# A change to a kernel

A Trainium2 kernel in raw Bass. Each change is traced through the code before it is run; then its result is given, and at the end why.

## The inputs

From the reference program:

~~~python
kernel_name = 'mk_gnn_ffn_d4_gnn_r32_7aec33'
~~~

The reference program's inputs, by name, type and shape:

~~~text
x: float32 [3125, 256]
src: int32 [53125]
dst: int32 [53125]
edge_attr_3: float32 [53125, 3]
edge_weight: float32 [53125]
L0_gnn_W_neigh: float32 [256, 256]
L0_gnn_W_self: float32 [256, 256]
L0_gnn_b_self: float32 [256]
L0_ffn_attention_mask: float32 [8, 1, 1, 128]
L0_ffn_wr: float32 [256, 1]
L0_ffn_br: float32 [1]
L0_ffn_w1: float32 [256, 1024]
L0_ffn_b1: float32 [1024]
L0_ffn_w2: float32 [1024, 256]
L0_ffn_b2: float32 [256]
L1_gnn_W: float32 [256, 256]
L1_gnn_a_src: float32 [8, 32]
L1_gnn_a_dst: float32 [8, 32]
L1_gnn_edge_W: float32 [256, 3]
L1_gnn_edge_b: float32 [256]
L1_gnn_bias: float32 [256]
L1_ffn_gate_w: float32 [256, 8]
L1_ffn_gate_b: float32 [8]
L1_ffn_w1: float32 [8, 256, 1024]
L1_ffn_b1: float32 [8, 1024]
L1_ffn_w2: float32 [8, 1024, 256]
L1_ffn_b2: float32 [8, 256]
L2_gnn_weight_l: float32 [256, 256]
L2_gnn_bias_l: float32 [256]
L2_gnn_weight_r: float32 [256, 256]
L2_gnn_bias_r: float32 [256]
L2_ffn_gamma: float32 [256]
L2_ffn_beta: float32 [256]
L2_ffn_Wr: float32 [256, 8]
L2_ffn_br: float32 [8]
L2_ffn_W1: float32 [8, 256, 512]
L2_ffn_b1: float32 [8, 512]
L2_ffn_W2: float32 [8, 512, 256]
L2_ffn_b2: float32 [8, 256]
L3_gnn_W1: float32 [256, 128]
L3_gnn_b1: float32 [128]
L3_gnn_W2: float32 [128, 256]
L3_gnn_b2: float32 [256]
L3_ffn_W1: float32 [256, 1024]
L3_ffn_b1: float32 [1024]
L3_ffn_Wg: float32 [1024, 8]
L3_ffn_bg: float32 [8]
L3_ffn_Wd: float32 [8, 1024, 256]
L3_ffn_bd: float32 [8, 256]
~~~

## The kernel

This version passes the check below. Parts that the changes do not touch are left out, as marked.

~~~python
import concourse.bass as bass
from concourse import mybir
from concourse.bass import ds
from contextlib import ExitStack
F32, I32, U32 = mybir.dt.float32, mybir.dt.int32, mybir.dt.uint32
ALU, ACT, AX = mybir.AluOpType, mybir.ActivationFunctionType, mybir.AxisListType
P = 128
NODES, D = 3125, 256
EDGES = 53125
NT = 26
ROWS = NT * P
FULL = NODES // P
# ... lines 13 to 19 left out
LN_FIRST = 12
LANES = 4
BF16 = mybir.dt.bfloat16
ST = 25
SRC = ST * P
# ... lines 25 to 32 left out
def tensors(nc, g, stack):
    def sb(name, shape, dt=F32):
        return stack.enter_context(nc.sbuf_tensor(g.tag + name, shape, dt))
    g.x = sb("x_nodes", [P, NT, D])
    g.xn = sb("xn_nodes", [P, NT, D])
# ... lines 38 to 49 left out
    g.eps = sb("eps", [P, 1])
    g.stats = sb("ln_stats", [P, NT, 6])
    g.mv = sb("ln_mean_var", [P, NT, 2])
    g.rstd = sb("ln_rstd", [P, NT])
    g.first_dst = sb("first_dst", [TC, 2])
    g.cell, g.repeats = sb("count_cell", [P, ET], I32), sb("repeats", [P, ET], BF16)
    g.counts = nc.dram_tensor("edge_counts", (SRC * CELLS, 1), BF16).ap()
# ... lines 57 to 62 stand in the diff
def load_graph(nc, g, a):
    with ExitStack() as stack:
        sem = lambda n: nc.alloc_semaphore(g.tag + n)
        x_cleared, idx_loaded = sem("x_cleared"), sem("idx_loaded")
        g.x_cuts = (0, 6, LN_FIRST, FULL)
# ... lines 68 to 72 left out
        first = stack.enter_context(nc.sbuf_tensor(g.tag + "pair_first", [1, ET // 2, 2], F32))
        of_pair = lambda v: v.rearrange("o (p k) -> o p k", k=2)[:, :, 0:1]
        block = stack.enter_context(nc.Block(g.tag + "load_graph"))
        @block.sync
        def _(sp):
            sp.dma_start(g.dstc[:, :], a.dst_cols).then_inc(idx_loaded, 16)
            sp.dma_start(g.srcc[:, 0:ET], a.src_cols).then_inc(idx_loaded, 16)
            sp.wait_ge(x_cleared, 1)
            for lo, hi, piece in zip(g.x_cuts, g.x_cuts[1:], g.x_in):
                sp.dma_start(g.x[:, lo:hi, :], a.x[lo * P:hi * P, :].rearrange("(t p) d -> p t d", p=P)).then_inc(piece, 16)
            sp.dma_start(g.x[0:REST, FULL, :], a.x[FULL * P:NODES, :]).then_inc(g.x_in[-1], 16)
# ... lines 84 to 114 left out
        def _(pe):
            pe.wait_ge(win, 2)
            pe.wait_ge(consts, 7)
            nc.tensor.matmul(g.ps[0][:, 0:ET], g.ones[0:1, :], first[0:1, :, :].rearrange("o p k -> o (p k)"), start=True, stop=True).then_inc(win_sum, 1)
# ... lines 119 to 138 left out
def layer_norm(nc, g, table, meanwhile=None, arrived=None):
    with ExitStack() as stack:
        sem = lambda n: nc.alloc_semaphore(g.tag + n)
        stat, aggr, root, inv, shifted, normed, scaled, stored = (sem("ln_" + n) for n in ("stat", "aggr", "root", "inv", "shifted", "normed", "scaled", "stored"))
        shift = stack.enter_context(nc.sbuf_tensor(g.tag + "ln_shift", [P, NT], F32))
        block = stack.enter_context(nc.Block(g.tag + "layer_norm"))
        halves, BY_ACT = ((0, LN_FIRST), (LN_FIRST, NT)), LN_FIRST + 4
        @block.vector
        def _(dve):
            def statistics(lo, hi):
# ... lines 149 to 170 left out
        def _(act):
            def rooted(h):
                lo, hi = halves[h]
                act.wait_ge(aggr, hi)
                nc.scalar.activation(g.rstd[:, lo:hi], g.mv[:, lo:hi, 1], ACT.Sqrt, bias=g.eps[:, 0:1]).then_inc(root, 1)
# ... lines 176 to 212 left out
def turn_sums(nc, g, name, chunks, den_t=None, den=None):
    with ExitStack() as stack:
        turned, back = nc.alloc_semaphore(g.tag + name + "_turned"), [nc.alloc_semaphore(g.tag + name + f"_back{k}") for k in range(2)]
        block = stack.enter_context(nc.Block(g.tag + name + "_turn_sums"))
# ... lines 217 to 228 left out
        def _(dve):
            for t in range(0, NT, 2):
                dve.wait_ge(turned, t + 1)
                last = nc.vector.tensor_copy(acc[:, t * W:(t + 1) * W], g.ps[t % 4][:, 0:W])
                if den is not None:
                    last = nc.vector.tensor_copy(den[:, t, :], g.ps[t % 4][:, W:W + HEADS])
                last.then_inc(back[0], 1)
            dve.wait_ge(back[0], NT // 2)
# ... lines 237 to 245 left out
def project(nc, g, name, weights, bias, width, stage, finish, chunks=2, meanwhile=None):
# ... lines 247 to 250 left out
        turned, lhs_ready, product, used = sem("_turned"), sem("_lhs_ready"), sem("_product"), sem("_used")
        rows = stack.enter_context(nc.sbuf_tensor(g.tag + name + "_rows", [P, 2, K, chunks * P], F32))
        lhs = stack.enter_context(nc.sbuf_tensor(g.tag + name + "_lhs", [P, 2, K * chunks * P], F32))
        block = stack.enter_context(nc.Block(g.tag + name))
# ... lines 255 to 260 left out
        def _(sp):
            if meanwhile is not None:
                meanwhile(sp)
        @block.gpsimd
        def _(pool):
            if any(who == "pool" for who, f in stage):
                with nc.gpsimd.Fori(0, NT // 2) as i:
                    for s in range(2):
                        staging(pool, "pool", 2 * i + s, s)
# ... lines 270 to 327 left out
def load_weights(nc, g, name, pairs):
    with ExitStack() as stack:
        loaded = nc.alloc_semaphore(g.tag + name + "_loaded")
        block = stack.enter_context(nc.Block(g.tag + name + "_load"))
        @block.sync
        def _(sp):
            for dst, src in pairs:
                sp.dma_start(dst, src).then_inc(loaded, 16)
            sp.wait_ge(loaded, 16 * len(pairs))
def loads(nc, g, name, pairs):
    loaded = nc.alloc_semaphore(g.tag + name + "_loaded")
# ... lines 339 to 349 left out
        for lo, hi, piece in zip(g.x_cuts, g.x_cuts[1:], g.x_in):
# ... lines 351 to 355 left out
        sb = lambda n, s: stack.enter_context(nc.sbuf_tensor(g.tag + n, s, F32))
        w_self, w_neigh, b_self, inv = sb("w_self", [P, 2, D]), sb("w_neigh", [P, 2, D]), sb("b_self", [1, D]), sb("inv_deg", [P, NT])
# ... lines 358 to 368 left out
        sb = lambda n, s, d=F32: stack.enter_context(nc.sbuf_tensor(g.tag + "sum_" + n, s, d))
# ... lines 370 to 372 left out
        cleared, negated, far, hot, summed, added, rows_in_, row_key, stored, step, last_seen, lined, spread, ones_cast = (sem(n) for n in (
            "cleared", "negated", "far", "hot", "tile_summed", "tile_added", "rows_in", "row_key", "stored", "step", "last_seen", "lined", "spread", "ones_cast"))
        matched, counted, turned, lifted, product, used, done = (sem(n) for n in (
            "matched", "counted", "turned", "lifted", "product", "used", "done"))
# ... lines 377 to 385 left out
        srcf, dstf, key, own, low, low_cell, high = (sb(n, [P, ET]) for n in ("srcf", "dstf", "key", "own", "low", "low_cell", "high"))
        high_i = sb("high_i", [P, ET], I32)
        xnt = g.acc[:, :, :].rearrange("p t d -> p (t d)").rearrange("p (c n) -> p c n", c=2)
        block = stack.enter_context(nc.Block(g.tag + "sum_edges"))
# ... lines 390 to 419 left out
        def _(pool):
            for t in range(ET):
                if t >= U:
                    pool.wait_ge(summed, (t - U) // 2 + 1)
                nc.gpsimd.indirect_dma_start(rows[:, t % U, :], None, table,
                                             bass.IndirectOffsetOnAxis(ap=g.srcc[:, t:t + 1].bitcast(U32), axis=0)).then_inc(gathered[t % U], 16)
# ... lines 426 to 448 left out
            def turn(n):
                if n >= 1:
                    pe.wait_ge(used, n)
                for c in range(2):
                    last = nc.tensor.transpose(g.ps[5][:, c * P:(c + 1) * P], g.xn[:, n, c * P:(c + 1) * P], g.ident[:, :])
                last.then_inc(turned, 1)
# ... lines 455 to 620 left out
def layer0_neighbours(nc, g, w_neigh, inv):
    with ExitStack() as stack:
        product, added = nc.alloc_semaphore(g.tag + "nb_product"), nc.alloc_semaphore(g.tag + "nb_added")
        block = stack.enter_context(nc.Block(g.tag + "neighbours"))
        @block.gpsimd
        def _(pool):
            place_weights(nc, g, pool, 0, SOON)
        @block.tensor
        def _(pe):
            for t in range(NT):
                if t >= 8:
                    pe.wait_ge(added, t - 7)
                for c in range(2):
                    last = nc.tensor.matmul(g.ps[t % 8][:, 0:D], g.acct[:, c, t * P:(t + 1) * P], w_neigh[:, c, :], start=(c == 0), stop=(c == 1))
                last.then_inc(product, 1)
        @block.vector
        def _(dve):
            for t in range(NT):
                dve.wait_ge(product, t + 1)
                nc.vector.scalar_tensor_tensor(out=g.x[:, t, :], in0=g.ps[t % 8][:, 0:D], scalar=inv[:, t:t + 1], in1=g.x[:, t, :],
                                               op0=ALU.mult, op1=ALU.add).then_inc(added, 1)
            dve.wait_ge(added, NT)
class NormTurn:
    def __init__(self, nc, g, name, stack, xnt):
        self.nc, self.g, self.xnt = nc, g, xnt
        self.stat, self.aggr, self.root, self.inv, self.shifted, self.by_act, self.by_dve, self.turned, self.placed = (nc.alloc_semaphore(g.tag + name + n) for n in (
            "_stat", "_aggr", "_root", "_inv", "_shifted", "_by_act", "_by_dve", "_turned", "_placed"))
        self.shift = stack.enter_context(nc.sbuf_tensor(g.tag + name + "_shift", [P, NT], F32))
        self.halves = ((0, LN_FIRST), (LN_FIRST, NT))
        self.bank = lambda t: g.ps[6 + t % 2][:, 0:D]
    def normed(self, eng, t):
        if t < LN_FIRST:
            eng.wait_ge(self.by_act, t + 1)
        else:
            eng.wait_ge(self.by_dve, t - LN_FIRST + 1)
    def turn(self, pe, t):
        self.normed(pe, t)
        if t >= 2:
            pe.wait_ge(self.placed, t - 1)
        for c in range(2):
            last = self.nc.tensor.transpose(self.bank(t)[:, c * P:(c + 1) * P], self.g.xn[:, t, c * P:(c + 1) * P], self.g.ident[:, :])
        last.then_inc(self.turned, 1)
    def turn_all(self, pe, lo, hi):
        for t in range(lo, hi):
            self.turn(pe, t)
        pe.wait_ge(self.placed, hi - 2)
    def scalar(self, act):
        nc, g = self.nc, self.g
        def rooted(h):
            lo, hi = self.halves[h]
            act.wait_ge(self.aggr, hi)
            nc.scalar.activation(g.rstd[:, lo:hi], g.mv[:, lo:hi, 1], ACT.Sqrt, bias=g.eps[:, 0:1]).then_inc(self.root, 1)
        rooted(0)
        act.wait_ge(self.shifted, 1)
        for t in range(LN_FIRST):
            nc.scalar.activation(g.xn[:, t, :], g.x[:, t, :], ACT.Identity, bias=self.shift[:, t:t + 1], scale=g.rstd[:, t:t + 1]).then_inc(self.by_act, 1)
        rooted(1)
    def vector(self, dve):
        nc, g = self.nc, self.g
        def statistics(lo, hi):
            for t in range(lo, hi):
                nc.vector.bn_stats(g.stats[:, t, :], g.x[:, t, :]).then_inc(self.stat, 1)
            dve.wait_ge(self.stat, hi)
            for t in range(lo, hi):
                nc.vector.bn_aggr(g.mv[:, t, :], g.stats[:, t, :]).then_inc(self.aggr, 1)
        statistics(0, LN_FIRST)
        dve.wait_ge(self.root, 1)
        nc.vector.reciprocal(g.rstd[:, 0:LN_FIRST], g.rstd[:, 0:LN_FIRST]).then_inc(self.inv, 1)
        dve.wait_ge(self.inv, 1)
        nc.vector.scalar_tensor_tensor(out=self.shift[:, 0:LN_FIRST], in0=g.mv[:, 0:LN_FIRST, 0], scalar=-1.0, in1=g.rstd[:, 0:LN_FIRST],
                                       op0=ALU.mult, op1=ALU.mult).then_inc(self.shifted, 1)
        statistics(LN_FIRST, NT)
        for t in range(4):
            self.place(dve, t)
        dve.wait_ge(self.root, 2)
        nc.vector.reciprocal(g.rstd[:, LN_FIRST:NT], g.rstd[:, LN_FIRST:NT]).then_inc(self.inv, 1)
        dve.wait_ge(self.inv, 2)
        for t in range(LN_FIRST, NT):
            nc.vector.tensor_scalar(g.xn[:, t, :], g.x[:, t, :], g.mv[:, t, 0:1], g.rstd[:, t:t + 1],
                                    ALU.subtract, ALU.mult).then_inc(self.by_dve, 1)
# ... lines 701 to 706 stand in the diff
H0 = 1024
NEG = -3.0e38
def layer0_ffn(nc, g, a, table):
    scratch = nc.dram_tensor("score_scratch", (ROWS,), F32).ap()
    with ExitStack() as stack:
        sb = lambda n, s: stack.enter_context(nc.sbuf_tensor(g.tag + n, s, F32))
        wr, br = sb("wr_rows", [P, D]), sb("br", [P, 1])
        w1, b1, w2, b2 = sb("l0_w1", [P, 2, H0]), sb("l0_b1", [P, H0 // P]), sb("l0_w2", [P, H0 // P, D]), sb("l0_b2", [P, D])
        scores, gate, srow, xnt = sb("scores", [P, NT]), sb("gate", [P, NT]), sb("score_row", [P, ROWS]), g.acct
        weights = [(wr[:, :], across(a.l0f_wr)), (br[:, :], across(a.l0f_br)), (w1[:, :, :], rows_in(a.l0f_w1)),
                   (b1[:, :], a.l0f_b1_cols), (w2[:, :, :], rows_in(a.l0f_w2)), (b2[:, :], a.l0f_b2.to_broadcast([P, D]))]
        G = 2 * P
        NF = H0 // P
        with ExitStack() as s2:
            sem = lambda n: nc.alloc_semaphore(g.tag + "mod_" + n)
            ranked, selected, hidden, active, summed, used, passed, biased, gated = (sem(n) for n in
# ... lines 723 to 725 left out
            before = s2.enter_context(nc.sbuf_tensor(g.tag + "before", [P, P], F32))
# ... lines 727 to 729 left out
            loaded, front = sem("loaded"), NormTurn(nc, g, "mod_front", s2, xnt)
# ... lines 731 to 741 left out
            def _(sp):
                for dst, src in weights:
                    sp.dma_start(dst, src).then_inc(loaded, 16)
                sp.wait_ge(copied, 1)
                sp.dma_start(scratch.rearrange("(t p) -> t p", p=P), score_rows[:, :]).then_inc(stored, 16)
                sp.wait_ge(stored, 16)
                sp.dma_start(srow[:, :], across(scratch)).then_inc(across_in, 16)
# ... lines 749 to 778 left out
            def _(act):
# ... lines 780 to 783 left out
                for i in range(0, ROWS // G):
                    w = min(G, NODES - i * G)
                    for f in range(NF):
# ... lines 787 to 789 left out
                        nc.scalar.activation(ht[:, f, 0:w], g.ps[f % 4][:, 0:w], ACT.Gelu_apprx_tanh,
                                             bias=b1[:, f:f + 1]).then_inc(active, 1)
# ... lines 792 to 853 left out
HEADS, HD = 8, 32
# ... lines 855 to 864 left out
        sb = lambda n, s, d=F32: stack.enter_context(nc.sbuf_tensor(g.tag + n, s, d))
        alpha, bias = sb("alpha", [P, ET, HEADS]), sb("bias", [P, D])
# ... lines 867 to 870 left out
def gat_features(nc, g, a, htable, kept, alpha, dst_chunks, bias):
    parts = nc.dram_tensor("attr_parts", (3, 3 * ET * P), BF16).ap()
    w_parts = nc.dram_tensor("edge_w_parts", (3, 4, D), BF16).ap()
    with ExitStack() as stack:
        sb = lambda n, s, d=F32: stack.enter_context(nc.sbuf_tensor(g.tag + n, s, d))
        hs, w_rows = sb("h_nodes", [P, NT, AW]), sb("edge_w_rows", [ENC, D], BF16)
        ids = g.acc[:, :, :].rearrange("p t d -> p (t d)")[:, CE + 2:CE + 2 + 2 * ET].rearrange("p (t k) -> p t k", k=2)
        with ExitStack() as s2:
            sem = lambda n: nc.alloc_semaphore(g.tag + "f_" + n)
            sb2 = lambda n, s, d=F32: s2.enter_context(nc.sbuf_tensor(g.tag + "f_" + n, s, d))
            loaded, edge_w_in, attr_in, w_stored, w_placed, parts_stored, rows_stored = (sem(n) for n in (
                "loaded", "edge_w_in", "attr_in", "w_parts_stored", "w_rows_placed", "parts_stored", "rows_stored"))
            stat, aggr, root, inv, averaged, centred = (sem(n) for n in ("stat", "aggr", "root", "inv", "averaged", "centred"))
# ... lines 884 to 892 left out
            CUTS, BANK = (0, 4, 13, NT), (2, 3, 4, 6)
# ... lines 894 to 948 left out
                def turn(t):
                    if t >= 2:
                        pe.wait_ge(lhs_ready, t - 1)
                    for c in range(2):
                        last = nc.tensor.transpose(g.ps[t % 2][:, c * P:(c + 1) * P], g.x[:, t, c * P:(c + 1) * P], g.ident[:, :])
                    last.then_inc(turned, 1)
# ... lines 955 to 970 left out
                def rooted(h):
                    lo, hi = CUTS[h], CUTS[h + 1]
                    act.wait_ge(aggr, hi)
                    nc.scalar.activation(g.rstd[:, lo:hi], g.mv[:, lo:hi, 1], ACT.Sqrt, bias=g.eps[:, 0:1]).then_inc(root, 1)
# ... lines 975 to 991 left out
                def statistics(lo, hi):
                    for t in range(lo, hi):
                        nc.vector.bn_stats(g.stats[:, t, :], g.x[:, t, :]).then_inc(stat, 1)
                    dve.wait_ge(stat, hi)
                    for t in range(lo, hi):
                        nc.vector.bn_aggr(g.mv[:, t, :], g.stats[:, t, :]).then_inc(aggr, 1)
# ... lines 998 to 1053 left out
        sb = lambda n, s, d=F32: stack.enter_context(nc.sbuf_tensor(g.tag + "s_" + n, s, d))
# ... lines 1055 to 1060 left out
        block = stack.enter_context(nc.Block(g.tag + "edge_scores"))
        hflat = hs[:, :, :].rearrange("p t d -> p (t d)")
        @block.gpsimd
        def _(pool):
            for t in range(ET):
                if t >= U and t % Q == 0:
                    pool.wait_ge(put[t // Q % PARTS], 16 * (t // U))
                nc.gpsimd.indirect_dma_start(rows[:, t % U, :], None, htable,
                                             bass.IndirectOffsetOnAxis(ap=g.srcc[:, t:t + 1].bitcast(U32), axis=0)).then_inc(gathered[t % U], 16)
# ... lines 1070 to 1115 left out
        def _(act):
            for t in range(ET):
                act.wait_ge(encoded, t + 1)
                if t >= 4:
                    act.wait_ge(mixed, t - 3)
                nc.scalar.activation(enc[:, t % 4, :], g.ps[t % 4][:, 0:D], ACT.Relu).then_inc(relued, 1)
# ... lines 1122 to 1178 left out
        sb = lambda n, s, d=F32: stack.enter_context(nc.sbuf_tensor(g.tag + n, s, d))
        turned, placed, step, diff, ends, wide, expd, shared, back, home, breaks, barred, scanned, opened = (sem(n) for n in (
            "turned", "placed", "step", "diff", "ends", "wide", "exp", "shared", "back", "home", "breaks", "barred", "scanned", "opened"))
# ... lines 1182 to 1185 left out
        dist, same, before = sb("dist", [P, P], I32), sb("same_head", [P, P], I32), sb("chunk_mask", [P, 2, P])
# ... lines 1187 to 1190 left out
        block = stack.enter_context(nc.Block(g.tag + "edge_softmax"))
# ... lines 1192 to 1204 left out
        def _(pool):
            nc.gpsimd.memset(no_edges[:, :], 0.0).then_inc(blank, 1)
            nc.gpsimd.iota(dist[:, :], [[-1, P]], base=0, channel_multiplier=1).then_inc(diff, 1)
            place_weights(nc, g, pool, PLACED[2], PLACED[3])
# ... lines 1209 to 1325 left out
        sb = lambda n, s, d=F32: stack.enter_context(nc.sbuf_tensor(g.tag + "w_" + n, s, d))
        loaded = [sem(f"loaded{k}") for k in range(RG)]
        weighed, summed, added, cleared, negated, far, hot, biased, turned, raised = (sem(n) for n in (
            "weighed", "summed", "added", "cleared", "negated", "far", "hot", "biased", "turned", "raised"))
# ... lines 1330 to 1333 left out
        block = stack.enter_context(nc.Block(g.tag + "weighted_sum"))
        @block.sync
        def _(sp):
            for k in range(ET // Q):
                if k >= RG:
                    sp.wait_ge(weighed, Q // 2 * (k - RG + 1))
                sp.dma_start(rows[:, k % RG, :, :], kept[k]).then_inc(loaded[k % RG], 16)
        @block.gpsimd
        def _(pool):
            for t in range(ST):
                nc.gpsimd.tensor_tensor(g.x[:, t, :], g.x[:, t, :], bias[:, :], ALU.add).then_inc(biased, 1)
            place_weights_beside(nc, g, pool, PLACED[3], PLACED[4], summed, 1, PAIRS)
# ... lines 1346 to 1418 left out
def route(nc, g, name, logits, picks, capacity, slots, r, src, table, place=None, meanwhile=None):
    with ExitStack() as stack:
        sem = lambda n: nc.alloc_semaphore(g.tag + name + n)
        sb = lambda n, s, d=F32: stack.enter_context(nc.sbuf_tensor(g.tag + name + n, s, d))
        step, masks, counted, shifted, expd, table_stored, sorted_hot, scaled_hot, inverted, idled = (sem(n) for n in (
            "_step", "_masks", "_counted", "_shifted", "_exp", "_table_stored", "_sorted_hot", "_scaled_hot", "_inverted", "_idled"))
# ... lines 1425 to 1430 left out
        parts, weight_left = sb("_parts", [P, 3, NT], BF16), sb("_weight_left", [P, NT])
# ... lines 1432 to 1434 left out
        best, first = [sb(f"_best{k}", [P, NT]) for k in range(2)], sb("_first", [P, NT])
        pick = [sb(f"_pick{k}", wide) for k in range(picks)]
        tmp, rest, every, cum, totals, incl = sb("_tmp", wide), sb("_rest", wide), sb("_every", wide), sb("_cum", wide), sb("_totals", wide), sb("_incl", wide)
        zeros, ni, nf, ends = sb("_zeros", [P, NT]), sb("_ni", [P, E], I32), sb("_nf", [P, E]), sb("_ends", [P, E])
        start, rowf, flag, start_row, tile_no, owner = sb("_start", [P, E]), sb("_rowf", [P, NT]), sb("_flag", [P, NT]), sb("_start_row", [P, NT]), sb("_tile_no", [1, 64]), sb("_owner", [1, 64])
        expt, z = sb("_expt", wide), sb("_z", [P, NT])
        block = stack.enter_context(nc.Block(g.tag + name))
# ... lines 1442 to 1444 left out
        def _(sp):
            if meanwhile is not None:
                meanwhile(sp)
            if table is None:
                return
            sp.dma_start(table.rearrange("(t p) d -> p t d", p=P), src[:, :, :]).then_inc(table_stored, 16)
            sp.wait_ge(table_stored, 16)
# ... lines 1452 to 1596 left out
def new_route(nc, g, stack, name, picks, rows, weighs=False):
    r = Route()
    sb = lambda n, s, d=F32: stack.enter_context(nc.sbuf_tensor(g.tag + name + n, s, d))
# ... lines 1600 to 1610 left out
    return nc.gpsimd.indirect_dma_start(rows, None, table, bass.IndirectOffsetOnAxis(ap=r.take[:, t:t + 1].bitcast(U32), axis=0))
def put_rows(nc, r, y, t):
    return nc.gpsimd.indirect_dma_start(r.back, bass.IndirectOffsetOnAxis(ap=r.put[:, t:t + 1].bitcast(U32), axis=0), y, None)
def norm_gate(nc, g, name, wg, pairs, bias, logits, out, zeros, clears, g_cols=None, b_cols=None, start=None, place=None):
# ... lines 1615 to 1620 left out
        stat, aggr, root, inv, shifted, normed, scaled, widened = (sem(n) for n in (
            "_stat", "_aggr", "_root", "_inv", "_shifted", "_normed", "_scaled", "_widened"))
        turned, placed, product, lined, back, folded, summed = (sem(n) for n in (
            "_turned", "_placed", "_product", "_lined", "_back", "_folded", "_summed"))
        sb = lambda n, sh: stack.enter_context(nc.sbuf_tensor(g.tag + name + n, sh, F32))
# ... lines 1626 to 1696 left out
            def place(q):
                lo, hi = QUADS[q]
                for c in range(2):
                    act.wait_ge(turned, 2 * q + c + 1)
                    nc.scalar.activation(g.acct[:, c, lo * P:hi * P], g.ps[q % 2 * 2 + c][:, 0:(hi - lo) * P], ACT.Copy).then_inc(placed, 1)
# ... lines 1702 to 1932 left out
def layer2_ffn(nc, g, a, table):
    with ExitStack() as stack:
# ... lines 1935 to 1937 left out
        NC = H2 // P
# ... lines 1939 to 1946 left out
        with ExitStack() as s2:
            sb2 = lambda n, s: s2.enter_context(nc.sbuf_tensor(g.tag + n, s, F32))
# ... lines 1949 to 1958 left out
        with ExitStack() as s2:
# ... lines 1960 to 2029 left out
            def _(act):
                def lift_rows(i):
                    for s in range(2):
# ... lines 2033 to 2036 left out
                        for c in range(2):
                            last = nc.scalar.activation(xt[:, s, c * P:(c + 1) * P], g.ps[s][:, c * P:(c + 1) * P], ACT.Identity,
                                                        bias=b_cols[:, c:c + 1], scale=g_cols[:, c:c + 1])
# ... lines 2040 to 2051 left out
            def _(dve):
                own = [nc.vector.alloc_register(g.tag + f"dve_owner{s}") for s in range(2)]
# ... lines 2054 to 2094 left out
def layer3_ffn(nc, g, a, table):
    NF = H3 // P
    half = H3 // 2
    hidden_rows = nc.dram_tensor("hidden_rows", (NODES, H3), F32).ap()
    with ExitStack() as stack:
# ... lines 2100 to 2102 left out
        rows_stored, last_in = [nc.alloc_semaphore(g.tag + f"rows_stored{k}") for k in range(RING)], nc.alloc_semaphore(g.tag + "last_in")
        w1, b1, wd, bd = sb("w1", [P, 2, H3]), sb("b1", [P, NF]), sb("wd", [P, NF, E * D]), g.acc[:, :, :].rearrange("p t d -> p (t d)")[:, 0:E * D]
        with ExitStack() as s1:
            sb1 = lambda n, s: s1.enter_context(nc.sbuf_tensor(g.tag + n, s, F32))
            wg, bg, logits = sb1("wg", [P, NF, E]), sb1("bg", [P, E]), sb1("logits", [P, NT, E])
            weights = [(w1[:, :, :], rows_in(a.l3f_w1)), (b1[:, :], a.l3f_b1_cols), (wg[:, :, :], rows_in(a.l3f_wg)), (bg[:, :], a.l3f_bg.to_broadcast([P, E]))]
            with ExitStack() as s2:
                sem = lambda n: nc.alloc_semaphore(g.tag + "g_" + n)
                xnt = g.acct
                G, NI, COL = 2 * P, ROWS // (2 * P), 32
                gb = lambda n, sh: s2.enter_context(nc.sbuf_tensor(g.tag + "g_" + n, sh, F32))
                fold, rest = gb("fold", [P, E]), g.acc[:, :, :].rearrange("p t d -> p (t d)")[:, E * D + 2 * NF * G:]
                wg_cols, quarters = rest[:, 0:NF * COL].rearrange("p (f c) -> p f c", c=COL), rest[:, NF * COL:NF * COL + G]
                ht = g.acc[:, :, :].rearrange("p t d -> p (t d)")[:, E * D:E * D + 2 * NF * G].rearrange("p (s f n) -> p s f n", s=2, f=NF)
                hidden, active, product, lifted, summed, used, loaded, no_nodes, blank_cols, cols_ready, fold_ready = (sem(n) for n in (
# ... lines 2118 to 2124 stand in the diff
                rows_out = wd[:, NF - 1, :].rearrange("p (k h) -> p k h", k=RING)
                of_experts = [(wd[:, f, :].rearrange("p (e h) -> p e h", e=E), a.l3f_wd[:, f * P:(f + 1) * P, :].rearrange("e p h -> p e h")) for f in range(NF)]
                experts = of_experts[0:NF - 1] + [(bd, across(a.l3f_bd))]
                EARLY = 4
                nodes_stored = sem("nodes_stored")
                @block.sync
# ... lines 2131 to 2143 stand in the diff
                    sp.wait_ge(experts_in, 16 * len(experts))
                    sp.wait_ge(nodes_stored, 16)
                @block.tensor
                def _(pe):
                    pe.sem_inc(hidden, 4)
                    def hidden_part(i, lo, hi):
                        w = width(i)
                        for f in range(lo, hi):
                            pe.wait_ge(active, NF * i + f + 1)
# ... lines 2153 to 2156 left out
                    def router(i):
                        w = width(i)
                        pe.wait_ge(active, NF * (i + 1) + 4)
# ... lines 2160 to 2167 left out
                    def fold_quarters(i):
# ... lines 2169 to 2175 left out
                        last.then_inc(summed, 1)
                    def rows_back(i, k):
# ... lines 2178 to 2180 left out
                        if k == 0:
                            pe.wait_ge(front.placed, min(2 * i + 6, NT))
                        if n >= 2:
                            pe.wait_ge(rowed, n - 1)
                        s, h = k // 2, k % 2
# ... lines 2186 to 2194 stand in the diff
                            pe.wait_ge(rowed, 4 * (i - 1))
                        if i >= 1:
                            for t in range(2 * i + 2, min(2 * i + 4, NT)):
                                front.turn(pe, t)
                        hidden_part(i, 2, 4)
                        if i >= 1:
                            router(i - 1)
                            rows_back(i - 1, 0)
                        hidden_part(i, 4, 5)
# ... lines 2204 to 2206 left out
                        if i >= 1:
                            rows_back(i - 1, 2)
                        hidden_part(i, 6, 7)
                        if i >= 1:
                            fold_quarters(i - 1)
                            rows_back(i - 1, 3)
                        hidden_part(i, 7, 8)
                    router(NI - 1)
                    for k in range(4):
                        rows_back(NI - 1, k)
# ... lines 2217 to 2226 stand in the diff
                        for f in range(NF):
                            act.wait_ge(hidden, NF * i + f + 5)
                            nc.scalar.activation(ht[:, i % 2, f, 0:w], g.ps[f % 4][:, 0:w], ACT.Gelu, bias=b1[:, f:f + 1]).then_inc(active, 1)
                @block.vector
                def _(dve):
# ... lines 2232 to 2239 left out
                    def lift_rows(i, k):
# ... lines 2241 to 2243 left out
                        t, h = n // 2, n % 2
                        if h == 0 and t >= RING:
                            dve.wait_ge(rows_stored[t % RING], 16 * (t // RING))
# ... lines 2247 to 2253 stand in the diff
                        if i >= 1:
                            dve.wait_ge(summed, i)
                        nc.vector.tensor_copy(quarters[:, 0:w], g.ps[4][:, 0:w]).then_inc(lifted, 1)
                        for k in range(3):
                            lift_rows(i, k)
                        dve.wait_ge(summed, i + 1)
# ... lines 2260 to 2265 stand in the diff
            def last_of_experts(sp):
                for k in range(RING):
                    sp.wait_ge(rows_stored[k], 16 * ((ST - 1 - k) // RING + 1))
                sp.dma_start(*of_experts[NF - 1]).then_inc(last_in, 16)
                sp.wait_ge(last_in, 16)
            route(nc, g, "top_route", logits, 1, None, None, r, None, None, meanwhile=last_of_experts)
        with ExitStack() as s2:
            sem = lambda n: nc.alloc_semaphore(g.tag + "e_" + n)
            sb2 = lambda n, s: s2.enter_context(nc.sbuf_tensor(g.tag + "e_" + n, s, F32))
# ... lines 2275 to 2277 left out
            nodes_in, biased, nodes = [sem(f"nodes_in{s}") for s in range(IN)], sem("biased"), g.xn[:, 0:IN, :]
# ... lines 2279 to 2285 left out
            def _(pe):
                own = [nc.tensor.alloc_register(g.tag + f"owner{s}") for s in range(2)]
# ... lines 2288 to 2317 left out
            def _(act):
                for t in range(T3):
                    if t >= 4:
                        act.wait_ge(product, t // 2 * 2 - 2)
                    act.wait_ge(turned[0], t + 1)
                    to, of = lift(t, 0)
                    nc.scalar.activation(to, of, ACT.Copy).then_inc(lifted[0], 1)
            @block.vector
            def _(dve):
                own = [nc.vector.alloc_register(g.tag + f"dve_owner{s}") for s in range(2)]
# ... lines 2328 to 2375 left out
class StepNorm:
    def __init__(self, nc, g, name, stack, cuts):
        self.nc, self.g, self.cuts = nc, g, cuts
        self.stat, self.aggr, self.root, self.inv, self.shifted, self.by_act, self.by_dve = (nc.alloc_semaphore(g.tag + name + n) for n in (
            "_stat", "_aggr", "_root", "_inv", "_shifted", "_by_act", "_by_dve"))
        self.shift = stack.enter_context(nc.sbuf_tensor(g.tag + name + "_shift", [P, NT], F32))
        self.BY_ACT = cuts[-2] + 4
    def normed(self, eng, t):
        if t < self.BY_ACT:
            eng.wait_ge(self.by_act, t + 1)
        else:
            eng.wait_ge(self.by_dve, t - self.BY_ACT + 1)
    def scalar(self, act):
        nc, g = self.nc, self.g
        for h, (lo, hi) in enumerate(zip(self.cuts, self.cuts[1:])):
            act.wait_ge(self.aggr, hi)
            nc.scalar.activation(g.rstd[:, lo:hi], g.mv[:, lo:hi, 1], ACT.Sqrt, bias=g.eps[:, 0:1]).then_inc(self.root, 1)
            act.wait_ge(self.shifted, h + 1)
            for t in range(lo, min(hi, self.BY_ACT)):
                nc.scalar.activation(g.xn[:, t, :], g.x[:, t, :], ACT.Identity, bias=self.shift[:, t:t + 1], scale=g.rstd[:, t:t + 1]).then_inc(self.by_act, 1)
# ... lines 2396 to 2534 left out
            def statistics(t):
                dve.wait_ge(added, t + 1)
                nc.vector.bn_stats(g.stats[:, t, :], g.x[:, t, :]).then_inc(stat, 1)
                if t:
                    dve.wait_ge(stat, t)
                    nc.vector.bn_aggr(g.mv[:, t - 1, :], g.stats[:, t - 1, :]).then_inc(aggr, 1)
# ... lines 2541 to 2612 left out
    def turn(self, pe, t):
        nc, g = self.nc, self.g
        pe.wait_ge(self.collected, t + 1)
        if t >= self.cuts[1]:
            pe.wait_ge(self.evicted, t)
        for c in range(2):
            last = nc.tensor.transpose(self.raw(t)[:, c * P:(c + 1) * P], g.x[:, t, c * P:(c + 1) * P], g.ident[:, :])
        last.then_inc(self.turned, 1)
# ... lines 2621 to 2671 left out
        def statistics(t):
            dve.wait_ge(self.collected, t + 1)
            nc.vector.bn_stats(g.stats[:, t, :], g.x[:, t, :]).then_inc(self.stat, 1)
            dve.wait_ge(self.stat, t + 1)
            nc.vector.bn_aggr(g.mv[:, t, :], g.stats[:, t, :]).then_inc(self.aggr, 1)
# ... lines 2677 to 2734 left out
class Middle:
    def __init__(self, nc, g, stack, k):
        sem = lambda n: nc.alloc_semaphore(g.tag + "mid_" + n)
        self.nc, self.g, self.k = nc, g, k
        self.turned, self.added, self.scaled, self.shifted, self.relued, self.high, self.rested, self.middle, self.low = (sem(n) for n in (
            "turned", "added", "scaled", "shifted", "relued", "high", "rested", "middle", "low"))
        self.rest = k.out[:, 0:8 * C3].rearrange("p (s d) -> p s d", s=2)
        self.span = lambda b: (4 * b * C3, min(4 * b + 4, ST) * C3)
        self.owners_ready, self.owners_count = None, 0
# ... lines 2744 to 2778 left out
    def vector(self, dve):
# ... lines 2780 to 2784 left out
        def shift(b):
# ... lines 2786 to 2803 left out
def count_products(nc, g, name, lead, parts, owners, out, own=None):
    S = 5
    with ExitStack() as stack:
# ... lines 2807 to 2864 left out
        def _(act):
            first = NODES - tail
# ... lines 2867 to 2871 left out
            nc.scalar.activation(extra_parts[:, 0, :], g.ps[7][0:TC, 0:2 * C3], ACT.Copy).then_inc(cut, 1)
# ... lines 2873 to 2878 left out
        def _(pool):
            lead.gpsimd(pool)
        @block.vector
        def _(dve):
# ... lines 2883 to 2885 left out
            nc.vector.tensor_tensor(extra_rest[:, :], g.ps[7][0:TC, 0:2 * C3], extra_parts[:, 0, :], ALU.subtract).then_inc(left, 1)
            dve.wait_ge(cut, 2)
            nc.vector.tensor_tensor(extra_parts[:, 2, :], extra_rest[:, :], extra_parts[:, 1, :], ALU.subtract).then_inc(left, 1)
            for b in range(1, BANKS - 1, 2):
                dve.wait_ge(done, b + 1)
                nc.vector.tensor_copy(out[:, b * 512:(b + 1) * 512], g.ps[b][:, :]).then_inc(out_ready, 1)
            dve.wait_ge(done, BANKS)
            nc.vector.tensor_tensor(out[:, tail:NODES], out[:, tail:NODES], g.ps[BANKS - 1][:, 0:NODES - tail], ALU.add).then_inc(out_ready, 1)
def layer3_gnn(nc, g, a, table):
# ... lines 2895 to 2925 stand in the diff
    with ExitStack() as stack:
        tensors(nc, g, stack)
        table = nc.dram_tensor("xn_rows", (ROWS, D), F32).ap()
        load_graph(nc, g, a)
        g.out = out
        for s in stages:
            g.tag = s.__name__ + "_"
            held = nc.snapshot_sems()
            s(nc, g, a, table)
# ... lines 2935 to 2985 left out
~~~

## The check

Each version is built for the chip and then run in the instruction-level simulator with its race detector on. The run must end, and the outputs must be finite and agree with the reference within bounds. A version can fail by a data race, a semaphore race, a deadlock, NaN or inf, wrong values, a read of memory that it has not written, or a refusal by the build. The simulator fills memory that was never written with NaN and refuses most reads of bytes that still belong to an earlier tile. The race detector takes semaphore waits and drains, with what follows from them, as order. Queue order serves between TensorE's matmuls and transposes, except in the row-tile case below; on another engine it does not order a compute instruction's write after an earlier compute instruction's read, whatever the distance. It also counts as data races, when nothing orders them, two engines on one PSUM bank and 32-partition quadrant, reads included; two matmuls from different row tiles of one tiling mode into one bank and quadrant; and two Pool instructions in which different Q7 cores both read or both write the same 16 partitions, the cores being counted from each operand's start partition. A wait on an engine's compute instruction covers its earlier compute instructions. Most reads of SBUF or PSUM bytes last written under another tensor's name are refused, padding included.

## Change 1, to the kernel above

~~~diff
--- before.py
+++ after.py
@@ -57,6 +57,8 @@
     g.counts_in = [nc.alloc_semaphore(f"counts_in{k}") for k in range(LANES)]
     g.share_cell, g.shares = sb("share_cell", [P, ET], I32), sb("shares", [P, ET])
     g.pick_weight = g.shares[:, 0:2 * NT].rearrange("p (k t) -> p k t", k=2)
+    g.end_w, g.end_scale = g.shares[:, 2 * NT:2 * NT + D], g.shares[:, 2 * NT + D:3 * NT + D]
+    g.end_sums = g.xn[:, :, :].rearrange("p t d -> p (t d)")[:, NT // 2 * D:NT // 2 * D + SRC]
     g.weights = nc.dram_tensor("edge_weights", (WT * P * SRC, 1), F32).ap()
     g.weights_in = [nc.alloc_semaphore(f"weights_in{k}") for k in range(LANES)]
     g.ps = [stack.enter_context(nc.psum_tensor(f"bank{b}", [P, 512], F32)) for b in range(8)]
@@ -701,6 +703,80 @@
     def place(self, dve, t):
         dve.wait_ge(self.turned, t + 1)
         self.nc.vector.tensor_copy(self.xnt[:, :, t * P:(t + 1) * P], self.bank(t).rearrange("p (c n) -> p c n", c=2)).then_inc(self.placed, 1)
+class EndTurn(NormTurn):
+    CUTS = (0, 2, 6, LN_FIRST, NT)
+    LATE = 3
+    def __init__(self, nc, g, name, stack, xnt):
+        super().__init__(nc, g, name, stack, xnt)
+        self.ended, self.summed = (nc.alloc_semaphore(g.tag + name + n) for n in ("_ended", "_summed"))
+        self.end_bank = lambda t: g.ps[t if t < 6 else 4 + t % 2][:, 0:D]
+    def end(self, pe, lo, hi):
+        for t in range(lo, hi):
+            if t >= 6:
+                pe.wait_ge(self.summed, t - 1)
+            self.nc.tensor.matmul(self.end_bank(t), self.g.end_sums[:, t * P:(t + 1) * P], self.g.end_w[:, :], start=True, stop=True).then_inc(self.ended, 1)
+    def rooted(self, act, h):
+        lo, hi = self.CUTS[h], self.CUTS[h + 1]
+        act.wait_ge(self.aggr, hi)
+        self.nc.scalar.activation(self.g.rstd[:, lo:hi], self.g.mv[:, lo:hi, 1], ACT.Sqrt, bias=self.g.eps[:, 0:1]).then_inc(self.root, 1)
+    def scalar(self, act):
+        nc, g = self.nc, self.g
+        for h in range(self.LATE):
+            self.rooted(act, h)
+            act.wait_ge(self.shifted, h + 1)
+            for t in range(self.CUTS[h], self.CUTS[h + 1]):
+                nc.scalar.activation(g.xn[:, t, :], g.x[:, t, :], ACT.Identity, bias=self.shift[:, t:t + 1], scale=g.rstd[:, t:t + 1]).then_inc(self.by_act, 1)
+    def add_end(self, dve, lo, hi):
+        nc, g = self.nc, self.g
+        for t in range(lo, hi):
+            dve.wait_ge(self.ended, t + 1)
+            nc.vector.scalar_tensor_tensor(out=g.x[:, t, :], in0=self.end_bank(t), scalar=g.end_scale[:, t:t + 1], in1=g.x[:, t, :],
+                                           op0=ALU.mult, op1=ALU.add).then_inc(self.summed, 1)
+    def statistics(self, dve, lo, hi):
+        nc, g = self.nc, self.g
+        for t in range(lo, hi):
+            dve.wait_ge(self.summed, min(t + 1, ST))
+            nc.vector.bn_stats(g.stats[:, t, :], g.x[:, t, :]).then_inc(self.stat, 1)
+    def averages(self, dve, h):
+        nc, g = self.nc, self.g
+        lo, hi = self.CUTS[h], self.CUTS[h + 1]
+        dve.wait_ge(self.stat, hi)
+        for t in range(lo, hi):
+            nc.vector.bn_aggr(g.mv[:, t, :], g.stats[:, t, :]).then_inc(self.aggr, 1)
+        dve.wait_ge(self.root, h + 1)
+        nc.vector.reciprocal(g.rstd[:, lo:hi], g.rstd[:, lo:hi]).then_inc(self.inv, 1)
+        dve.wait_ge(self.inv, h + 1)
+    def shifts(self, h):
+        nc, g = self.nc, self.g
+        lo, hi = self.CUTS[h], self.CUTS[h + 1]
+        nc.vector.scalar_tensor_tensor(out=self.shift[:, lo:hi], in0=g.mv[:, lo:hi, 0], scalar=-1.0, in1=g.rstd[:, lo:hi],
+                                       op0=ALU.mult, op1=ALU.mult).then_inc(self.shifted, 1)
+    def vector(self, dve):
+        for h in range(self.LATE):
+            lo, hi = self.CUTS[h], self.CUTS[h + 1]
+            middle = lo + (hi - lo) // 2
+            self.add_end(dve, lo, middle)
+            self.statistics(dve, lo, middle)
+            for t in range(2 * h - 2, 2 * h):
+                if t >= 0:
+                    self.place(dve, t)
+            self.add_end(dve, middle, hi)
+            self.statistics(dve, middle, hi)
+            self.averages(dve, h)
+            self.shifts(h)
+        for t, (lo, hi) in ((4, (LN_FIRST, 15)), (5, (15, 18))):
+            self.add_end(dve, lo, hi)
+            self.place(dve, t)
+        self.add_end(dve, 18, ST)
+    def late(self, dve, i):
+        nc, g = self.nc, self.g
+        first = self.CUTS[self.LATE]
+        self.statistics(dve, first + 5 * i, min(first + 5 * i + 5, NT))
+        if first + 5 * i + 5 >= NT:
+            self.averages(dve, self.LATE)
+            for t in range(first, NT):
+                nc.vector.tensor_scalar(g.xn[:, t, :], g.x[:, t, :], g.mv[:, t, 0:1], g.rstd[:, t:t + 1],
+                                        ALU.subtract, ALU.mult).then_inc(self.by_dve, 1)
 PLACED = (33, 141, 161, 185, 375, 391, 407)
 COUNTED = (112, 300, 336, 348, 370)
 KEEP = max(1, int(0.5 * NODES)) - 1
@@ -2118,7 +2194,8 @@
                     "hidden", "active", "product", "lifted", "summed", "used", "loaded", "no_nodes", "blank_cols", "cols_ready", "fold_ready"))
                 width = lambda i: min(G, NODES - i * G)
                 tiles = lambda i: -(-width(i) // P)
-                front = NormTurn(nc, g, "top_front", s2, xnt)
+                front = EndTurn(nc, g, "top_front", s2, xnt)
+                SPREAD = 3
                 block = s2.enter_context(nc.Block(g.tag + "gate"))
                 HALVES = 2 * ST
                 rows_turned, rowed, experts_in = sem("rows_turned"), sem("rowed"), sem("experts_in")
@@ -2131,13 +2208,15 @@
                 def _(sp):
                     for dst, src in weights:
                         sp.dma_start(dst, src).then_inc(loaded, 16)
-                    sp.dma_start(table.rearrange("(t p) d -> p t d", p=P), g.x[:, :, :]).then_inc(nodes_stored, 16)
                     for dst, src in experts[0:EARLY]:
                         sp.dma_start(dst, src).then_inc(experts_in, 16)
                     for t in range(ST):
                         n = min(P, NODES - t * P)
                         sp.wait_ge(rowed, 2 * t + 2)
                         sp.dma_start(hidden_rows[t * P:t * P + n, :], rows_out[0:n, t % RING, :]).then_inc(rows_stored[t % RING], 16)
+                        if t == 8:
+                            sp.wait_ge(front.summed, ST)
+                            sp.dma_start(table.rearrange("(t p) d -> p t d", p=P), g.x[:, :, :]).then_inc(nodes_stored, 16)
                         if t % 3 == 2 and EARLY + t // 3 < len(experts):
                             dst, src = experts[EARLY + t // 3]
                             sp.dma_start(dst, src).then_inc(experts_in, 16)
@@ -2186,9 +2265,29 @@
                         for f in range(4):
                             last = nc.tensor.transpose(g.ps[6 + k % 2][:, f * P:(f + 1) * P], ht[:, i % 2, 4 * h + f, s * P:(s + 1) * P], g.ident[:, :])
                         last.then_inc(rows_turned, 1)
-                    front.turn_all(pe, 0, 4)
+                    front.end(pe, 0, 6)
+                    for t in range(2):
+                        front.turn(pe, t)
                     pe.wait_ge(loaded, 64)
-                    for i in range(NI):
+                    pe.wait_ge(front.summed, 4)
+                    beside = ((8, 9, 9, 10, 11, 12, 12, 12), (14, 15, 17, 19, 21, 23, 24, ST))
+                    ends = 6
+                    for i in range(2):
+                        pe.wait_ge(front.placed, 2 * i + 2)
+                        for f in range(NF):
+                            hidden_part(i, f, f + 1)
+                            front.end(pe, ends, beside[i][f])
+                            ends = beside[i][f]
+                            if f == 1:
+                                for t in range(2 * i + 2, 2 * i + 4):
+                                    front.turn(pe, t)
+                    pe.wait_ge(front.summed, ST)
+                    router(0)
+                    for k in range(3):
+                        rows_back(0, k)
+                    fold_quarters(0)
+                    rows_back(0, 3)
+                    for i in range(2, NI):
                         pe.wait_ge(front.placed, min(2 * i + 2, NT))
                         hidden_part(i, 0, 2)
                         if i >= 2:
@@ -2217,10 +2316,12 @@
                     fold_quarters(NI - 1)
                 @block.scalar
                 def _(act):
+                    act.sem_inc(active, 4)
                     front.scalar(act)
-                    act.sem_inc(active, 4)
                     for i in range(NI):
                         w = width(i)
+                        if i == SPREAD + 1:
+                            front.rooted(act, front.LATE)
                         if i >= 2:
                             act.wait_ge(product, i - 1)
                             act.wait_ge(rows_turned, 4 * (i - 1))
@@ -2247,7 +2348,7 @@
                         dve.wait_ge(rows_turned, n + 1)
                         nc.vector.tensor_copy(rows_out[:, t % RING, h * half:(h + 1) * half], g.ps[6 + k % 2][:, :]).then_inc(rowed, 1)
                     for i in range(NI):
-                        for t in range(2 * i + 4, min(2 * i + 6, NT)):
+                        for t in range(max(2 * i + 4, 6), min(2 * i + 6, NT)):
                             front.place(dve, t)
                         w, n = width(i), tiles(i)
                         dve.wait_ge(product, i + 1)
@@ -2260,6 +2361,8 @@
                         nc.vector.tensor_tensor(logits[:, 2 * i:2 * i + n, :], g.ps[5][:, 0:n * E].rearrange("p (t e) -> p t e", e=E),
                                                 bg[:, :].unsqueeze(1).to_broadcast([P, n, E]), ALU.add).then_inc(used, 1)
                         lift_rows(i, 3)
+                        if i < SPREAD:
+                            front.late(dve, i)
                     dve.wait_ge(used, NI)
                     dve.wait_ge(rowed, HALVES)
                     dve.wait_ge(no_nodes, 1)
@@ -2895,31 +2998,14 @@
     with ExitStack() as stack:
         sb = lambda n, s, d=F32: stack.enter_context(nc.sbuf_tensor(g.tag + n, s, d))
         k = Core()
-        k.w1, k.w2, k.b1, k.b2 = sb("w1", [P, 2, C3]), sb("w2", [P, D]), sb("b1", [P, C3]), sb("b2", [P, D])
-        k.dinv, k.dinv2, k.own = sb("dinv", [P, NT]), sb("dinv2", [P, NT]), sb("own", [P, P], BF16)
+        k.w1, k.w2, k.b1, k.b2 = sb("w1", [P, 2, C3]), g.end_w, sb("b1", [P, C3]), sb("b2", [P, D])
+        k.dinv, k.dinv2, k.own = g.end_scale, sb("dinv2", [P, NT]), sb("own", [P, P], BF16)
         k.owners, k.parts = sb("owners", [TC, 2, SRC], BF16), sb("parts", [P, 3, ST * C3], BF16)
         k.nodes, k.hs = g.acct[:, 0, 0:SRC], g.acct[:, 1, :]
         sums = g.acc[:, :, :].rearrange("p t d -> p (t d)")
         k.out, k.shift = sums[:, 0:SRC], sums[:, ROWS:ROWS + SRC]
-        w2, dinv, out = k.w2, k.dinv, k.out
         count_products(nc, g, "gcn_sum1", lambda stack: Front(nc, g, a, stack, k), k.parts, k.owners, k.out)
-        count_products(nc, g, "gcn_sum2", lambda stack: Middle(nc, g, stack, k), k.parts, k.owners, k.out, own=k.own)
-        with ExitStack() as s2:
-            product, placed = nc.alloc_semaphore(g.tag + "end_product"), nc.alloc_semaphore(g.tag + "end_placed")
-            block = s2.enter_context(nc.Block(g.tag + "gcn_end"))
-            @block.tensor
-            def _(pe):
-                for t in range(ST):
-                    if t >= 8:
-                        pe.wait_ge(placed, t - 7)
-                    nc.tensor.matmul(g.ps[t % 8][:, 0:D], out[:, t * P:(t + 1) * P], w2[:, :], start=True, stop=True).then_inc(product, 1)
-            @block.vector
-            def _(dve):
-                for t in range(ST):
-                    dve.wait_ge(product, t + 1)
-                    nc.vector.scalar_tensor_tensor(out=g.x[:, t, :], in0=g.ps[t % 8][:, 0:D], scalar=dinv[:, t:t + 1], in1=g.x[:, t, :],
-                                                   op0=ALU.mult, op1=ALU.add).then_inc(placed, 1)
-                dve.wait_ge(placed, ST)
+        count_products(nc, g, "gcn_sum2", lambda stack: Middle(nc, g, stack, k), k.parts, k.owners, g.end_sums, own=k.own)
 def build(nc, a, out, stages):
     g = Core()
     g.tag = ""
~~~

### Trace

1. The hunks, in order.
- tensors: views g.end_w = shares[:, 52:308], g.end_scale = shares[:, 308:334], and g.end_sums = flat xn columns 3328 to 6528.
- EndTurn: new semaphores ended and summed. end_bank is banks 0 to 5, then 4 and 5. CUTS = (0, 2, 6, 12, 26), LATE = 3.
- Gate setup: front becomes an EndTurn, and SPREAD = 3.
- Gate sync: the store of g.x into table moves to t == 8, behind summed >= ST.
- Gate tensor: end matmuls interleave with hidden parts of i = 0 and 1 through the table `beside`.
- Gate scalar: sem_inc(active, 4) moves ahead of front.scalar, and rooted(3) comes at i == 4.
- Gate vector: placing in the loop starts at tile 6, and late(i) runs for i < 3.
- layer3_gnn: w2 and dinv become the shared views, sum2 writes end_sums, and the gcn_end block is removed.

2. Do the views fit? ET is the edge tile count, 53125 / 128 rounded up to 416, so 334 fits. pick_weight ends at column 52, so there is no overlap with end_w. xn has 26 * 256 = 6656 columns and end_sums ends at 6528. Both are slices of existing tensors, so names stay the same and no space is added.

3. Does normalising overwrite end_sums before the matmuls read it? ScalarE writes xn tiles 0 to 11, columns below 3072, while end_sums starts at 3328. Tiles 12 to 25 are written in `late` only when first + 5i + 5 >= 26, at i = 2. Before that, VectorE has waited `dve.wait_ge(self.ended, t + 1)` up to t = 24. Those waits close it.

4. The last end matmul, t = 24, reads end_sums columns 3072 to 3199, while the printed results reach only NODES = 3125. Columns 3125 to 3199 are xn tile 25, columns 53 to 127. NormTurn and its like write xn for t up to NT in earlier stages, under the same name. The result lands in rows past the nodes, and `width` and `n` cut those off. Whether Front or Middle uses xn otherwise is left out.

5. Are the PSUM banks safe? end(0, 6) fills banks 0 to 5. Hidden products use ps[f % 4], and before them stands `pe.wait_ge(front.summed, 4)`, so the readers of banks 0 to 3 are done. end(6) waits summed >= 5, which covers tile 4's read of bank 4. end(7) waits 6, and end(8) waits 7, covering tile 6. Banks 4 and 5 go to the router only after summed >= ST. Turns use banks 6 and 7 and wait placed >= t - 1. rows_back(0, 0) waits placed >= 6, and vector() places exactly tiles 0 to 5. No bank fault is seen.

6. Do the first waits progress? TensorE issues end 0 to 5, so ended = 6. VectorE h = 0 adds tiles 0 and 1, then statistics and aggr = 2. ScalarE takes rooted(0), root = 1, VectorE shifts, and ScalarE normalises tiles 0 and 1, so by_act = 2. TensorE turns 0 and 1, so turned = 2. loaded reaches 4 * 16 = 64. VectorE h = 1 adds 2 and 3 (summed = 4), places 0 and 1, adds 4 and 5 (summed = 6), and aggr = 6. ScalarE rooted(1) follows and by_act becomes 6.

7. TensorE loop i = 0. hidden_part waits `pe.wait_ge(active, NF * i + f + 1)`. `act.sem_inc(active, 4)` now comes first, so active = 4 and f = 0 to 3 pass. NF is 8, from the calls hidden_part(i, 7, 8) and from the eight entries of `beside`.
- f = 0: end(6, 8) waits summed 5 and 6, both met. ended = 8.
- f = 1: end(8, 9) waits summed 7. VectorE h = 2 adds tile 6 once ended is 7, so it is met. ended = 9. Turns 2 and 3 need by_act 3 and 4 and placed 1 and 2, all met.
- f = 2: the bound is 9, so nothing is issued.
- f = 3: end(9, 10) waits summed 8, met by tiles 6 and 7. ended = 10.
- f = 4: hidden_part waits active >= 5.

8. Who raises active from 4 to 5? Only the first Gelu, `.then_inc(active, 1)`, which ScalarE issues after `front.scalar(act)` returns. scalar runs h = 0, 1, 2, and at h = 2 rooted waits `act.wait_ge(self.aggr, hi)` with hi = CUTS[3] = 12. aggr stands at 6.

9. Can VectorE bring aggr to 12 with ended = 10? At h = 2, lo = 6, hi = 12, middle = 9. add_end(6, 9) passes, statistics 6 to 8 pass, and place(2) and place(3) pass with turned = 4. add_end(9, 12): tile 9 needs ended 10, met. Tile 10 needs ended 11. TensorE issues end(10) only after f = 4's hidden part, through `beside[0][4]` = 11, and end(11) after f = 5, through 12. averages(2), which raises aggr past 6, stands behind these adds.

10. The cycle: TensorE at f = 4 waits for active 5. ScalarE waits for aggr 12 before any Gelu. VectorE waits for ended 11. TensorE owes that matmul after its own wait. Could another order break it? Each of these waits is in its engine's own stream, and the instruction that would satisfy it stands behind another of the three. The lines left out of hidden_part follow the printed wait, so they cannot help TensorE past it. The table would have to reach 12 by f = 3, and it holds 10.

11. Remaining places. The moved store sits behind rowed >= 18, and its summed wait is met only after the cycle point. From i = 2 the hidden parts need placed up to 26. rooted(3) at i == 4 needs aggr 26, which late(2) supplies. Turns of tiles 12 and up need by_dve, which needs that root. Turning of tiles 6 and 7 begins at i = 2 under `if i >= 1`. None of this is reached.

12. Weighing. No race is seen in the part that runs, and the bank hand-overs close. The three-engine cycle holds on every schedule, at the gate block of the last feed-forward layer, with ended = 10, aggr = 6 and active = 4. The forecast is a hang there.

Verdict before the run: it deadlocks (chance of passing: 3 in 100).

### Result

The version deadlocked.

~~~text
DeadlockException: Deadlock detected!
simulate(): machine quiescent with 64 timeline(s) still parked — deadlock:
  core 0 I-49831: parked on SemWait { wait: SyncWait { sync_type: semaphore, id: 145, ant_name: Some("layer3_ffn_g_rowed"), wait_mode: sem_ge_imm, wait_value: Some(2), wait_reg: None }, receive_overhead_ns: 0 }
  core 0 I-49935: parked on SemWait { wait: SyncWait { sync_type: semaphore, id: 123, ant_name: Some("layer3_ffn_g_active"), wait_mode: sem_ge_imm, wait_value: Some(5), wait_reg: None }, receive_overhead_ns: 29 }
  core 0 I-50834: parked on SemWait { wait: SyncWait { sync_type: semaphore, id: 134, ant_name: Some("layer3_ffn_top_front_aggr"), wait_mode: sem_ge_imm, wait_value: Some(12), wait_reg: None }, receive_overhead_ns: 8 }
[cut]
~~~

## Trying a fix

Step 10 found it: active 5 is TensorE at f = 4, aggr 12 is ScalarE in rooted(2), and rowed 2 is the sync queue downstream. The first row of `beside` holds 10 at f = 3; a repair must reach 12 there, after f = 1's turns. Row two stays.

~~~diff
--- before.py
+++ after.py
@@ -2271,5 +2271,5 @@
                     pe.wait_ge(loaded, 64)
                     pe.wait_ge(front.summed, 4)
-                    beside = ((8, 9, 9, 10, 11, 12, 12, 12), (14, 15, 17, 19, 21, 23, 24, ST))
+                    beside = ((8, 9, 10, 12, 12, 12, 12, 12), (14, 15, 17, 19, 21, 23, 24, ST))
                     ends = 6
                     for i in range(2):
~~~

With turned = 4 before f = 2, VectorE places tiles 2 and 3 and reaches summed 10, so end(9), end(10) and end(11) pass their waits for 8, 9 and 10. Then ended = 12 gives aggr 12, and ScalarE reaches its Gelus. Banks 4 and 5 stay guarded by summed; no space is added. Row two and rooted(3) trace through. The remaining risk is left-out uses of g.shares or g.xn, which the hang hid. Chance of passing: 83 in 100.

The patched version passed the check.

The run confirms the patch in the simulator: end matmuls 9 to 11 pass and the block ends; the patched version was not run on a chip. It cures the fault, with no wait added. It gives up end matmuls beside f = 4 and f = 5. "a repair must reach 12 there" is too strong: reordering ScalarE's stream could also serve. The feared left-out uses of g.shares or g.xn showed no fault in the run. "Row two and rooted(3) trace through" also rests on left-out lines, in hidden_part, router, fold_quarters, rows_back and lift_rows; the pass supports it in the simulator.

## Why change 1 failed

The deciding rule comes from the code: a wait must not stand, in its engine's stream, ahead of an increment on which that same wait depends through other engines. The Trainium skill's "Debugging Trainium Hangs" names an unsatisfiable set of waits as a cause of hangs, so a chip would hang too (not run). In the passing kernel the `gcn_end` block finished g.x before the gate block, so aggr needed no matmul of the gate block.

The trace in hindsight. The forecast was right, and steps 7 to 10 decided it. The message shows the waits of TensorE and ScalarE; the counts reached, and VectorE's wait for ended 11, come from the code. Step 4 left the other uses of xn to omitted lines; its claim that `width` and `n` cut off the rows past the nodes does not hold for the store of g.x into `table`, which takes every row. Step 10 took the omitted lines of hidden_part as standing behind the printed wait. The pass of the patched version supports steps 2 to 5 and 11 in the simulator for the views, banks and moved store, which the patch left alone; it proves nothing for a chip. The trace named no second fault, and the run showed none.

To carry over. When work is interleaved with waits in one engine's stream, follow each wait back through the other engines to the increments that it needs, and see that none of them stands behind that wait in the same stream. Here the end matmuls issued before the hidden wait at f = 4 had to cover the aggr count that ScalarE awaits before its first Gelu.
